# A change to a kernel

A Trainium2 kernel in Tile for eight cores. Each change is traced through the code before it is run; then its result is given, and at the end why.

## The inputs

From the reference program:

~~~python
kernel_name = 'mk_hybrid_d1_jaxref_r8_50ffb7'
~~~

The reference program's inputs, by name, type and shape, before any split over the cores:

~~~text
L0_attn_a_x: bfloat16 [16, 256, 128]
L0_attn_a_Wq: bfloat16 [128, 128]
L0_attn_a_Wk: bfloat16 [128, 128]
L0_attn_a_Wv: bfloat16 [128, 128]
L0_attn_a_Wo: bfloat16 [128, 128]
L0_attn_a_bo: bfloat16 [128]
L0_attn_a_rel_emb: bfloat16 [32, 16]
L0_attn_b_Wq: bfloat16 [128, 1024]
L0_attn_b_Wkv: bfloat16 [128, 2048]
L0_attn_b_Wout: bfloat16 [1024, 128]
L0_attn_b_bout: bfloat16 [128]
L0_ffn_gate_w: bfloat16 [16, 128]
L0_ffn_Wg: bfloat16 [16, 256, 128]
L0_ffn_Wu: bfloat16 [16, 256, 128]
L0_ffn_Wd: bfloat16 [16, 128, 256]
L0_ffn_Ws_g: bfloat16 [256, 128]
L0_ffn_Ws_u: bfloat16 [256, 128]
L0_ffn_Ws_d: bfloat16 [128, 256]
~~~

## The kernel

This version passes the check below.

~~~python
import math
from contextlib import nullcontext
import ml_dtypes
import numpy as np
import concourse.bass as bass
from concourse import mybir
from concourse.ap import AP
F32 = mybir.dt.float32
BF = mybir.dt.bfloat16
FH = mybir.dt.float16
FR = mybir.dt.float32r
U32 = mybir.dt.uint32
ACTF = mybir.ActivationFunctionType
OP = mybir.AluOpType
AX = mybir.AxisListType
PSUM = bass.MemoryType.PSUM
NEG = -1.0e30
def input_shard_spec():
    return {"L0_attn_a_x": (("core_a", "core_b", "hbm"), None, None)}
def _const_arrays():
    cols = {}
    parts = []
    pos = 0
    def put(name, a):
        nonlocal pos
        full = np.zeros((128, a.shape[1]), np.float32)
        full[: a.shape[0]] = a
        cols[name] = (pos, a.shape[1])
        parts.append(full)
        pos += a.shape[1]
    put("ident", np.eye(128, dtype=np.float32))
    put("rev", np.eye(128, dtype=np.float32)[::-1])
    split = pos
    p = np.arange(128)
    put("triu", (p[:, None] <= p[None, :]).astype(np.float32))
    e = np.arange(16)
    put("wmask", np.tile((e[None, None, :] == 4 * np.arange(4)[None, :, None] + (p // 32)[:, None, None]).reshape(128, 64), (1, 1)).astype(np.float32))
    put("slot", np.tile(np.repeat(np.arange(1, 33, dtype=np.float32), 16)[None, :], (128, 1)))
    pair = (p % 32) // 2
    inv = 1.0 / 10000.0 ** (np.arange(0, 32, 2, dtype=np.float64) / 32)
    ang = np.arange(256)[None, :] * inv[pair][:, None]
    put("cos", np.cos(ang))
    put("sin", np.sin(ang) * np.where(p % 2 == 0, -1.0, 1.0)[:, None])
    n = np.arange(384) - 127
    nn = np.maximum(n, 1).astype(np.float32)
    large = 16 + (np.log(nn / np.float32(16)).astype(np.float32) / np.float32(math.log(8.0)) * np.float32(16)).astype(np.int32)
    bucket = np.where(n < 16, np.maximum(n, 0), np.minimum(large, 31))
    oh = np.zeros((33, 384), np.float32)
    for m in range(384):
        if n[m] >= 0:
            oh[bucket[m], m] = 1.0
        else:
            oh[32, m] = NEG
    return np.concatenate(parts, axis=1).astype(ml_dtypes.bfloat16), cols, split, oh.astype(ml_dtypes.bfloat16)
def chain(*gens):
    for g in gens:
        yield from g
def drive(*streams):
    todo = [[t, n, g] for n, (t, g) in enumerate(streams)]
    while todo:
        cur = min(todo, key=lambda e: (e[0], e[1]))
        try:
            cur[0] += next(cur[2])
        except StopIteration:
            todo.remove(cur)
class Gen:
    def __init__(self, tc, ins, outs, pools):
        self.tc, self.nc, self.ins, self.outs = tc, tc.nc, ins, outs
        self.per, self.wk, self.sm, self.ps2, self.ps1, ps0 = pools
        bank = ps0.tile([128, 512], F32, name="bank")
        self.misc = [bank[:, 128 * b : 128 * b + 128] for b in range(2)]
    def mm(self, *a, **k):
        self.last_mm = self.nc.tensor.matmul(*a, **k).ins
        return self.last_mm
    def cst(self, name, rows=128):
        o, w = self.cols[name]
        return self.ct[0:rows, o : o + w]
    def setup(self):
        nc, per, ins = self.nc, self.per, self.ins
        arr, self.cols, cut, buck = _const_arrays()
        xb = per.tile([128, 4, 128], BF, name="xb")
        xs = ins["L0_attn_a_x"][:].rearrange("b (s p) d -> p b s d", p=128)
        self.ct = per.tile([128, arr.shape[1]], BF, name="ct")
        tab = nc.inline_tensor(arr, name="cst_tab")
        btab = nc.inline_tensor(buck, name="cst_bucket")
        bk = per.tile([33, 384], BF, name="bk")
        rel = per.tile([33, 16], BF, name="rel")
        nc.vector.memset(rel[:], 1.0)
        wa = per.tile([128, 4, 128], BF, name="wa")
        self.wa = wa
        nc.sync.dma_start(out=bk[:], in_=btab[:])
        nc.scalar.dma_start(out=rel[0:32, :], in_=ins["L0_attn_a_rel_emb"][:])
        nc.sync.dma_start(out=xb[:, 0:2, :], in_=xs[:, 0])
        nc.sync.dma_start(out=xb[:, 2:4, :], in_=xs[:, 1])
        nc.scalar.dma_start(out=self.ct[:, 0:cut], in_=tab[:, 0:cut])
        nc.scalar.dma_start(out=wa[:, 1, :], in_=ins["L0_attn_a_Wk"][:])
        nc.scalar.dma_start(out=wa[:, 0, :], in_=ins["L0_attn_a_Wq"][:])
        nc.scalar.dma_start(out=wa[:, 2, :], in_=ins["L0_attn_a_Wv"][:])
        self.xb = xb
        self.x = [per.tile([128, 2, 128], F32, name=f"x{b}") for b in range(2)]
        self.den = per.tile([128, 136], F32, name="den")
        self.ones = per.tile([128, 128], BF, name="ones")
        nc.vector.memset(self.ones[:], 1.0)
        self.warm = per.tile([128, 512], BF, name="warm")
        nc.vector.memset(self.warm[:], 1.0)
        self.mhalf = per.tile([128, 2], F32, name="mhalf")
        nc.vector.memset(self.mhalf[:], -0.5)
        self.onesf = per.tile([32, 128], F32, name="onesf")
        nc.vector.memset(self.onesf[:], 1.0)
        self.va = []
        for b in range(2):
            v = per.tile([128, 2, 16, 18], FH, name=f"va{b}")
            nc.vector.memset(v[:], 1.0)
            self.va.append(v)
        self.wkm = per.tile([128, 4, 128], BF, name="wkm")
        nc.vector.memset(self.wkm[:], 0.0)
        for k in range(4):
            nc.vector.tensor_copy(
                self.wkm[:, k].rearrange("p (g k e) -> p g k e", g=4, k=4)[:, :, k, :],
                wa[:, 1, :].rearrange("p (g k e) -> p g k e", g=4, k=4)[:, :, k, :],
            )
        pt = self.ps1.tile([128, 512], F32, name="pj")
        self.mm(pt[0:16, 0:384], lhsT=rel[:], rhs=bk[:], start=True, stop=True)
        tb = per.tile([16, 384], BF, name="tb")
        nc.scalar.copy(tb[:], pt[0:16, 0:384])
        junk = self.ps1.tile([128, 512], F32, name="pj")
        for _ in range(8):
            self.mm(junk[:], lhsT=self.ones[:], rhs=self.warm[:], start=True, stop=True)
        scr = nc.dram_tensor("toeplitz", [16, 384], BF)
        nc.sync.dma_start(out=scr[:], in_=tb[:])
        self.tp = per.tile([128, 16, 256], BF, name="tp")
        for k in range(4):
            nc.sync.dma_start(out=self.tp[:, k:16:4, :], in_=AP(scr, 384 * k, [[1, 128], [384 * 4, 4], [1, 256]]))
        nc.sync.dma_start(out=wa[:, 3, :], in_=ins["L0_attn_a_Wo"][:])
        bias = per.tile([1, 2, 128], BF, name="bias")
        nc.sync.dma_start(out=bias[:, 0, :], in_=ins["L0_attn_a_bo"][:].rearrange("(o d) -> o d", o=1))
        nc.sync.dma_start(out=bias[:, 1, :], in_=ins["L0_attn_b_bout"][:].rearrange("(o d) -> o d", o=1))
        self.bias = bias
        def transposed(name, src, rows, cols):
            t = per.tile([128, cols // 128, rows], BF, name=name)
            nc.sync.dma_start_transpose(out=t[:], in_=src)
            return t
        nc.sync.dma_start(out=self.ct[:, cut:], in_=tab[:, cut:])
        self.gwT = transposed("gwT", ins["L0_ffn_gate_w"][:], 16, 128)
        self.wsg = transposed("wsg", ins["L0_ffn_Ws_g"][:], 256, 128)
        self.wsu = transposed("wsu", ins["L0_ffn_Ws_u"][:], 256, 128)
        self.wg = transposed("wg", ins["L0_ffn_Wg"][:].rearrange("e f d -> (e f) d"), 4096, 128)
        self.wu = transposed("wu", ins["L0_ffn_Wu"][:].rearrange("e f d -> (e f) d"), 4096, 128)
        self.wsd = transposed("wsd", ins["L0_ffn_Ws_d"][:], 128, 256)
        self.wd = transposed("wd", ins["L0_ffn_Wd"][:].rearrange("e d f -> (e d) f"), 2048, 256)
        wq = per.tile([128, 1024], BF, name="wq")
        nc.sync.dma_start(out=wq[:], in_=ins["L0_attn_b_Wq"][:])
        wkv = per.tile([128, 2048], BF, name="wkv")
        nc.sync.dma_start(out=wkv[:], in_=ins["L0_attn_b_Wkv"][:])
        self.wo = per.tile([128, 8, 128], BF, name="wo")
        nc.sync.dma_start(out=self.wo[:], in_=ins["L0_attn_b_Wout"][:].rearrange("(c p) d -> p c d", p=128))
        self.wqk = (wq, wkv)
        self.wv = wkv
    def consts_a(self):
        nc, per = self.nc, self.per
        self.identf = per.tile([128, 128], F32, name="identf")
        nc.vector.tensor_copy(self.identf[:], self.cst("ident"))
    def consts_late(self):
        nc, per = self.nc, self.per
        self.woa = per.tile([128, 128], F32, name="woa")
        nc.gpsimd.tensor_copy(self.woa[:], self.wa[:, 3, :])
        self.identh = per.tile([128, 128], FH, name="identh")
        nc.gpsimd.tensor_copy(self.identh[:], self.cst("ident"))
        self.gwf = per.tile([128, 16], F32, name="gwf")
        self.mean = per.tile([128, 128], BF, name="mean")
        nc.gpsimd.memset(self.mean[:], 1.0 / 128)
    def gate_weights(self):
        nc = self.nc
        with self.tc.issue_after(self.mark):
            pt = self.ps1.tile([128, 512], F32, name="pj")
            self.mm(pt[:, 0:16], lhsT=self.mean[:], rhs=self.gwT[:, 0, :], start=True, stop=True)
        nc.vector.tensor_tensor(self.gwf[:], self.gwT[:, 0, :], pt[:, 0:16], OP.subtract)
    def rope_weights(self):
        nc, per = self.nc, self.per
        self.wrot = per.tile([128, 2, 3, 512], BF, name="wrot")
        with self.tc.issue_after(self.rs_mark):
            self.rope_copies()
    def rope_copies(self):
        nc = self.nc
        for i, w in enumerate(self.wqk):
            w4 = w[:, 0:1024].rearrange("p (h v r two) -> p h v r two", h=16, v=2, two=2)
            o = self.wrot[:, i].rearrange("p v (h r two) -> p v h r two", h=16, two=2)
            nc.gpsimd.tensor_copy(o[:, 0], w4[:, :, 0])
            nc.gpsimd.tensor_copy(o[:, 1, :, :, 0], w4[:, :, 0, :, 1])
            nc.gpsimd.tensor_copy(o[:, 1, :, :, 1], w4[:, :, 0, :, 0])
            nc.gpsimd.tensor_copy(o[:, 2], w4[:, :, 1])
    def load_x(self, b):
        self.nc.vector.tensor_copy(self.x[b][:], self.xb[:, 2 * b : 2 * b + 2, :])
    def stats(self, b, mult=1.0):
        nc, sm = self.nc, self.sm
        x = self.x[b]
        st = sm.tile([128, 2, 6], F32, name="st")
        mv = sm.tile([128, 2, 2], F32, name="mv")
        for s in range(2):
            d = nc.vector.bn_stats(out=st[:, s, :], in_=x[:, s, :])
        for s in range(2):
            d = nc.vector.bn_aggr(out=mv[:, s, :], in_=st[:, s, :])
        ve = sm.tile([128, 2], F32, name="ve")
        nc.vector.tensor_scalar(ve[:], mv[:, :, 1], scalar1=1e-5, scalar2=mult, op0=OP.add, op1=OP.mult)
        rs = sm.tile([128, 2], F32, name="rs")
        d = nc.gpsimd.tensor_tensor(rs[:], ve[:], self.mhalf[:], OP.pow)
        return mv, rs
    def norm(self, b, dtype, mult=1.0, eng=None, st=None):
        nc, wk = self.nc, self.wk
        x = self.x[b]
        mv, rs = st or self.stats(b, mult)
        xn = wk.tile([128, 2, 128], dtype, name="xn" if dtype == F32 else "xnh")
        for s in range(2):
            (eng or nc.vector).tensor_scalar(xn[:, s, :], x[:, s, :], scalar1=mv[:, s, 0:1], scalar2=rs[:, s : s + 1], op0=OP.subtract, op1=OP.mult)
        return xn
    def flip(self, xn):
        pt = self.ps1.tile([128, 512], F32, name="pj")
        for s in range(2):
            self.nc.tensor.transpose(pt[:, s * 128 : s * 128 + 128], in_=xn[:, s, :], identity=self.identf[:])
        return pt[:, 0:256]
    def transpose_to(self, dst, srcs, copy, dtype=BF):
        pt = self.ps1.tile([128, 1024], dtype, name="pj")
        n = len(srcs) * 128
        for i, s in enumerate(srcs):
            self.nc.tensor.transpose(pt[:, i * 128 : i * 128 + 128], in_=s, identity=self.identh[:] if dtype == FH else self.cst("ident"))
        copy(dst, pt[:, 0:n])
    def row_max_neg(self, mx):
        nc = self.nc
        nm = self.sm.tile([128, 2, 16], BF, name="nm")
        nc.vector.tensor_scalar(nm[:], mx[:], scalar1=-1.0, scalar2=None, op0=OP.mult)
        pt = self.ps1.tile([128, 1024], BF, name="pj")
        for qt in range(2):
            nc.tensor.transpose(pt[0:16, qt * 128 : qt * 128 + 128], in_=nm[:, qt, :], identity=self.cst("ident"))
        o = self.wk.tile([128, 256], BF, name="nmT")
        nc.vector.memset(o[:], 0.0)
        nc.vector.tensor_copy(o[0:16, :], pt[0:16, 0:256])
        return o
    def pick(self, h):
        return self.cst("ident")[:, h : h + 1].to_broadcast([128, 128])
    def check(self, flag):
        nc, sm = self.nc, self.sm
        cl = self.wk.tile([128, 136], F32, name="cl", tag="den")
        nc.vector.tensor_scalar(cl[:, 0:64], self.den[:, 0:64], scalar1=1e-25, scalar2=1e3, op0=OP.max, op1=OP.min)
        nc.vector.tensor_scalar(cl[:, 64:136], self.den[:, 64:136], scalar1=1e-25, scalar2=1e25, op0=OP.max, op1=OP.min)
        nc.vector.tensor_tensor(cl[:], cl[:], self.den[:], OP.not_equal)
        bad = sm.tile([128, 1], BF, name="bad")
        nc.vector.tensor_reduce(out=bad[:], in_=cl[:], axis=AX.X, op=OP.max)
        pt = self.ps1.tile([128, 512], F32, name="pj")
        self.mm(pt[0:1, 0:1], lhsT=bad[:], rhs=self.ones[:, 0:1], start=True, stop=True)
        nc.vector.tensor_copy(flag, pt[0:1, 0:1])
    def bias_a(self, sc, h0, mark=None):
        nc = self.nc
        rev = self.cst("rev")
        with self.tc.issue_after(mark) if mark else nullcontext():
            for gg in range(2):
                h = h0 + 4 * gg
                self.mm(sc[:, gg, 0:256], lhsT=rev, rhs=self.tp[:, h, :], start=True, stop=False, skip_group_check=True)
                self.mm(sc[:, gg, 256:384], lhsT=rev, rhs=self.tp[:, h, 0:128], start=False, stop=False, skip_group_check=True)
    def attn_a(self, b, safe):
        nc, wk, sm = self.nc, self.wk, self.sm
        x, va = self.x[b], self.va[b]
        xT = self.flip(self.norm(b, F32, mult=8 ** 0.5))
        hi = wk.tile([128, 256], BF, name="hi")
        lo = wk.tile([128, 256], BF, name="lo")
        nc.scalar.copy(hi[:], xT)
        nc.vector.tensor_tensor(lo[:], xT, hi[:], OP.subtract)
        hl = (hi, lo)
        yield 3.5
        pq = self.ps1.tile([128, 512], F32, name="pj")
        for k in range(2):
            self.mm(pq[:, 0:256], lhsT=self.wa[:, 0, :], rhs=hl[k][:], start=k == 0, stop=k == 1)
        qT = wk.tile([128, 256], FR, name="qT")
        nc.vector.tensor_copy(qT[:], pq[:, 0:256])
        pk = self.ps2.tile([128, 4, 256], F32, name="sc")
        for t in range(4):
            for k in range(2):
                last = self.mm(pk[:, t, :], lhsT=self.wkm[:, t, :], rhs=hl[k][:], start=k == 0, stop=k == 1)
        self.mark = last
        pv = self.ps1.tile([128, 512], F32, name="pj")
        for s in range(2):
            for kk in range(2):
                self.mm(pv[:, s * 128 : s * 128 + 128], lhsT=hl[kk][:, s * 128 : s * 128 + 128], rhs=self.wa[:, 2, :], start=kk == 0, stop=kk == 1)
        pv4 = pv[:, 0:256].rearrange("p (s h e) -> p s h e", s=2, h=16)
        nc.scalar.activation(va[:, :, :, 0:8], pv4, ACTF.Copy, scale=8 ** 0.25)
        nc.vector.scalar_tensor_tensor(out=va[:, :, :, 8:16], in0=pv4, scalar=8 ** 0.25, in1=va[:, :, :, 0:8], op0=OP.mult, op1=OP.subtract)
        km = wk.tile([128, 4, 256], FR, name="km")
        for half in range(2):
            nc.scalar.copy(km[:, 2 * half : 2 * half + 2], pk[:, 2 * half : 2 * half + 2])
        yield 2.0
        rev = self.cst("rev")
        nmT = None
        if safe:
            mx = sm.tile([128, 2, 16], F32, name="mx")
            for qt in range(2):
                nk = 128 * (qt + 1)
                for k in range(4):
                    for gp in range(2):
                        sc = self.ps2.tile([128, 2, 512], F32, name="sc")
                        for gg in range(2):
                            g = 2 * gp + gg
                            h = 4 * g + k
                            for kt in range(qt + 1):
                                o = (qt - kt) * 128
                                self.mm(sc[:, gg, kt * 128 : kt * 128 + 128], lhsT=self.tp[:, h, o : o + 128], rhs=rev, start=True, stop=False, skip_group_check=True)
                                self.mm(sc[:, gg, kt * 128 : kt * 128 + 128], lhsT=qT[32 * g : 32 * g + 32, qt * 128 : qt * 128 + 128], rhs=km[32 * g : 32 * g + 32, k, kt * 128 : kt * 128 + 128], start=False, stop=True, skip_group_check=True)
                        h0 = 8 * gp + k
                        nc.vector.tensor_reduce(out=mx[:, qt, h0 : h0 + 5 : 4], in_=sc[:, :, 0:nk], axis=AX.X, op=OP.max)
            nmT = self.row_max_neg(mx)
        pT = wk.tile([128, 16, 384], FH, name="pTa", tag="pT")
        av = []
        def weigh(k, gp):
            if not av:
                av.extend(self.ps1.tile([128, 512], F32, name="pj") for _ in range(2))
            for h in (8 * gp + k, 8 * gp + k + 4):
                for qt in range(2):
                    for kt in range(qt + 1):
                        o = qt * 128 if kt == 0 else 256
                        self.mm(av[qt][:, h * 18 : h * 18 + 17], lhsT=pT[:, h, o : o + 128], rhs=va[:, kt, h, 0:17], start=kt == 0, stop=kt == qt, skip_group_check=True)
        for k in range(4):
            for gp in range(2):
                sc = self.ps2.tile([128, 2, 512], F32, name="sc")
                h0 = 8 * gp + k
                if k == 0:
                    self.bias_a(sc, h0, self.mark)
                else:
                    self.bias_a(sc, h0)
                for gg in range(2):
                    h = h0 + 4 * gg
                    if safe:
                        self.mm(sc[:, gg, 0:256], lhsT=self.pick(h), rhs=nmT[:], start=False, stop=False, skip_group_check=True)
                        self.mm(sc[:, gg, 256:384], lhsT=self.pick(h), rhs=nmT[:, 128:256], start=False, stop=False, skip_group_check=True)
                for kt in range(2):
                    for gg in range(2):
                        r = 32 * (2 * gp + gg)
                        o = sc[:, gg, 0:256] if kt == 0 else sc[:, gg, 256:384]
                        last = self.mm(o, lhsT=km[r : r + 32, k, kt * 128 : kt * 128 + 128], rhs=qT[r : r + 32, kt * 128 : 256], start=False, stop=kt == 1, skip_group_check=True)
                nc.scalar.activation(pT[:, h0 : h0 + 5 : 4, :], sc[:, :, 0:384], ACTF.Exp)
                self.mark = last
                if (k, gp) != (0, 0):
                    weigh(k if gp else k - 1, 1 - gp)
                yield 0.9
        rl = self.den[:, b * 32 : b * 32 + 32].rearrange("p (q h o) -> p q h o", q=2, o=1)
        at = wk.tile([128, 2, 128], F32, name="at")
        weigh(3, 1)
        for qt in range(2):
            av4 = av[qt][:, 0:288].rearrange("p (h e) -> p h e", e=18)
            nc.vector.reciprocal(rl[:, qt], av4[:, :, 16:17])
            a4 = at[:, qt].rearrange("p (h e) -> p h e", e=8)
            nc.vector.tensor_reduce(out=a4, in_=av4[:, :, 0:16].rearrange("p h (k e) -> p h e k", k=2), axis=AX.X, op=OP.add)
            nc.vector.tensor_tensor(a4, a4, rl[:, qt].to_broadcast([128, 16, 8]), OP.mult)
            yield 0.9
        aTp = self.flip(at)
        aT = wk.tile([128, 256], F32, name="aT")
        nc.scalar.copy(aT[:], aTp)
        po = self.ps1.tile([128, 512], F32, name="pj")
        for s in range(2):
            self.mm(po[:, s * 128 : s * 128 + 128], lhsT=aT[:, s * 128 : s * 128 + 128], rhs=self.woa[:], start=True, stop=False)
            self.mm(po[:, s * 128 : s * 128 + 128], lhsT=self.ones[0:1, :], rhs=self.bias[:, 0, :], start=False, stop=True)
        nc.vector.tensor_tensor(x[:].rearrange("p s d -> p (s d)"), x[:].rearrange("p s d -> p (s d)"), po[:, 0:256], OP.add)
        yield 1.5
    def attn_b(self, b, safe, after=None):
        nc, wk, sm = self.nc, self.wk, self.sm
        x = self.x[b]
        xn = self.norm(b, FH)
        xt = wk.tile([128, 256], FH, name="xt")
        self.transpose_to(xt[:], [xn[:, s, :] for s in range(2)], nc.vector.tensor_copy, FH)
        yield 3.0
        o, _ = self.cols["cos"]
        cs = self.ct[:, o : o + 512]
        rot = wk.tile([128, 4, 2, 256], FH, name="rot")
        pas = wk.tile([128, 4, 2, 256], FH, name="pas")
        vb = wk.tile([128, 2, 1024], FH, name="vb")
        pT = wk.tile([128, 16, 512], BF, name="pTb", tag="pT")
        att = wk.tile([128, 2, 1024], FH, name="att")
        aT = wk.tile([128, 8, 256], FH, name="aTb", tag="att")
        rl = self.den[:, 64 + b * 32 : 96 + b * 32].rearrange("p (q h o) -> p q h o", q=2, o=1)
        def keys(t):
            sc = self.ps2.tile([128, 2, 512], F32, name="sc")
            for i in range(2):
                for v in range(2):
                    self.mm(sc[:, i, v * 256 : v * 256 + 256], lhsT=self.wrot[:, i, v, t * 128 : t * 128 + 128], rhs=xt[:], start=True, stop=True)
            pp = self.ps1.tile([128, 512], F32, name="pj")
            for i in range(2):
                self.mm(pp[:, i * 256 : i * 256 + 256], lhsT=self.wrot[:, i, 2, t * 128 : t * 128 + 128], rhs=xt[:], start=True, stop=True)
            tmp = wk.tile([128, 2, 512], FH, name="tmp")
            nc.vector.tensor_tensor(tmp[:], sc[:], cs.unsqueeze(1).to_broadcast([128, 2, 512]), OP.mult)
            (nc.vector if t == 0 else nc.gpsimd).tensor_tensor(rot[:, t, :, :], tmp[:, :, 0:256], tmp[:, :, 256:512], OP.add)
            nc.scalar.copy(pas[:, t].rearrange("p i q -> p (i q)"), pp[:])
        def scores(t):
            scs = [self.ps2.tile([128, 2, 512], F32, name="sc") for _ in range(2)]
            for kt in range(2):
                for i, src in enumerate((pas, rot)):
                    for hh in range(4):
                        r = 32 * hh
                        self.mm(scs[hh // 2][:, hh % 2, kt * 256 : kt * 256 + 256], lhsT=src[r : r + 32, t, 1, kt * 128 : kt * 128 + 128], rhs=src[r : r + 32, t, 0, :], start=i == 0, stop=i == 1 and not safe, skip_group_check=True)
            for j, sc in enumerate(scs):
                hp = 2 * t + j
                if safe:
                    for kt in range(2):
                        for hh in range(2):
                            self.mm(sc[:, hh, kt * 256 : kt * 256 + 256], lhsT=self.pick(2 * hp + hh), rhs=nmT[:], start=False, stop=True, skip_group_check=True)
                nc.scalar.activation(pT[:, 2 * hp : 2 * hp + 2, :], sc[:], ACTF.Exp, scale=0.125)
        def values(c):
            for s in range(2):
                pv = self.ps1.tile([128, 512], F32, name="pj")
                self.mm(pv[:], lhsT=xt[:, s * 128 : s * 128 + 128], rhs=self.wv[:, 1024 + c * 512 : 1536 + c * 512], start=True, stop=True)
                (nc.scalar.copy if s == 0 else nc.vector.tensor_copy)(vb[:, s, c * 512 : c * 512 + 512], pv[:])
        def weigh(qt, c):
            av = self.ps1.tile([128, 512], F32, name="pj")
            for hh in range(8):
                h = 8 * c + hh
                for kt in range(2):
                    self.mm(av[:, hh * 64 : hh * 64 + 64], lhsT=pT[:, h, kt * 256 + qt * 128 : kt * 256 + qt * 128 + 128], rhs=vb[:, kt, h * 64 : h * 64 + 64], start=kt == 0, stop=kt == 1, skip_group_check=True)
            nc.vector.tensor_tensor(att[:, qt, c * 512 : c * 512 + 512].rearrange("p (h e) -> p h e", e=64), av[:].rearrange("p (h e) -> p h e", e=64), rl[:, qt, 8 * c : 8 * c + 8, :].to_broadcast([128, 8, 64]), OP.mult)
        def sums(c):
            lp = self.misc[b][:, 100:116]
            for qt in range(2):
                for hh in range(8):
                    for kt in range(2):
                        self.mm(lp[:, qt * 8 + hh : qt * 8 + hh + 1], lhsT=pT[:, 8 * c + hh, kt * 256 + qt * 128 : kt * 256 + qt * 128 + 128], rhs=self.ones[:, 0:1], start=kt == 0, stop=kt == 1, skip_group_check=True)
            nc.vector.reciprocal(rl[:, :, 8 * c : 8 * c + 8, 0], lp[:, 0:16].rearrange("p (q h) -> p q h", q=2))
        def turn(qt, c):
            self.transpose_to(aT[:, 4 * c : 4 * c + 4, qt * 128 : qt * 128 + 128], [att[:, qt, (4 * c + i) * 128 : (4 * c + i) * 128 + 128] for i in range(4)], nc.scalar.copy, FH)
        nmT = None
        if safe:
            for t in range(4):
                keys(t)
            mx = sm.tile([128, 2, 16], F32, name="mx")
            for qt in range(2):
                for hp in range(8):
                    sc = self.ps2.tile([128, 2, 512], F32, name="sc")
                    for hh in range(2):
                        h = 2 * hp + hh
                        t, r = h // 4, 32 * (h % 4)
                        for i, src in enumerate((rot, pas)):
                            self.mm(sc[:, hh, 0:256], lhsT=src[r : r + 32, t, 0, qt * 128 : qt * 128 + 128], rhs=src[r : r + 32, t, 1, :], start=i == 0, stop=i == 1, skip_group_check=True)
                    nc.vector.tensor_reduce(out=mx[:, qt, 2 * hp : 2 * hp + 2], in_=sc[:, :, 0:256], axis=AX.X, op=OP.max)
            nmT = self.row_max_neg(mx)
        else:
            keys(0)
            yield 1.7
        for t in range(4):
            if t < 3 and not safe:
                keys(t + 1)
                yield 0.4
            scores(t)
            yield 0.9
            if t < 2:
                values(t)
            yield 0.9
            if t == 2:
                sums(0)
                weigh(0, 0)
                yield 0.3
                weigh(1, 0)
                yield 0.3
            if t == 3:
                turn(0, 0)
                turn(1, 0)
        sums(1)
        if after:
            after()
        yield 0.8
        for qt in range(2):
            weigh(qt, 1)
            yield 0.8
            turn(qt, 1)
            yield 0.5
        po = self.ps1.tile([128, 2, 128], F32, name="pj")
        for s in range(2):
            for h in range(2):
                self.mm(po[64 * h : 64 * h + 64, s, :], lhsT=self.identf[:, s:128:2], rhs=x[:, h, :], start=True, stop=False, skip_group_check=True, tile_position=(0, 64 * h))
            for c in range(8):
                self.mm(po[:, s, :], lhsT=aT[:, c, s:256:2], rhs=self.wo[:, c, :], start=False, stop=False, skip_group_check=True)
            self.mm(po[:, s, :], lhsT=self.ones[0:1, :], rhs=self.bias[:, 1, :], start=False, stop=True, skip_group_check=True)
        nc.vector.tensor_copy(x[:], po[:])
        yield 1.5
    def front(self, b, n, safe):
        nc, wk, sm = self.nc, self.wk, self.sm
        x = self.x[b]
        pt = self.flip(x)
        xtf = wk.tile([128, 256], F32, name="xtf")
        nc.scalar.copy(xtf[:], pt)
        mv, rs = self.stats(b)
        pl = self.misc[b]
        for s in range(2):
            self.mm(pl[:, s * 16 : s * 16 + 16], lhsT=xtf[:, s * 128 : s * 128 + 128], rhs=self.gwf[:], start=True, stop=True)
        lg = pl[:, 0:32].rearrange("p (s e) -> p s e", s=2)
        xn = self.norm(b, FH, st=(mv, rs), eng=nc.gpsimd)
        if b == 0:
            self.ex = sm.tile([128, 2, 2, 16], F32, name="ex")
            self.xn = [None, None]
        ex = self.ex[:, :, b]
        self.xn[b] = xn
        k = 128 + 4 * n + b
        if safe:
            mx = sm.tile([128, 2, 1], F32, name="lmx")
            nc.vector.tensor_reduce(out=mx[:, :, 0], in_=lg, axis=AX.X, op=OP.max)
            nc.vector.tensor_tensor(ex, lg, mx[:].to_broadcast([128, 2, 16]), OP.subtract)
            lg = ex
        for s in range(2):
            nc.scalar.activation(ex[:, s], lg[:, s], ACTF.Exp, scale=rs[:, s : s + 1], accum_out=self.den[:, k + 2 * s : k + 2 * s + 1])
        yield 3.0
    def route(self, n, after=None):
        nc, wk, sm = self.nc, self.wk, self.sm
        k = 128 + 4 * n
        rsu = sm.tile([128, 4, 1], F32, name="rsu")
        nc.vector.reciprocal(rsu[:, :, 0], self.den[:, k : k + 4])
        pr = sm.tile([128, 2, 32], F32, name="pr")
        nc.vector.tensor_tensor(pr[:].rearrange("p s (b e) -> p (s b) e", b=2), self.ex[:].rearrange("p s b e -> p (s b) e"), rsu[:].to_broadcast([128, 4, 16]), OP.mult)
        prh = sm.tile([128, 2, 32], FH, name="prh")
        self.rs_mark = nc.gpsimd.tensor_copy(prh[:], pr[:]).ins
        if after:
            after()
        pt = self.ps1.tile([128, 512], F32, name="pj")
        for s in range(2):
            nc.tensor.transpose(pt[0:32, s * 128 : s * 128 + 128], in_=pr[:, s, :], identity=self.identf[:])
        vals = sm.tile([32, 32], F32, name="vals")
        cur = pt[0:32, 0:256]
        for r in range(4):
            v8 = vals[:, 8 * r : 8 * r + 8]
            nc.vector.max(out=v8, in_=cur)
            if r < 3:
                nxt = wk.tile([32, 256], F32, name=f"tk{r}", tag="tk")
                nc.vector.match_replace(out=nxt[:], in_to_replace=v8, in_values=cur, imm_value=-1.0)
                cur = nxt[:]
        dg = sm.tile([32, 32], F32, name="dg")
        nc.vector.tensor_scalar(dg[:], self.identf[0:32, 0:32], scalar1=vals[:, 31:32], scalar2=None, op0=OP.mult)
        pm = self.misc[0][:, 32:64]
        self.mm(pm, lhsT=self.onesf[:], rhs=dg[:], start=True, stop=True)
        ms = sm.tile([128, 2, 32], BF, name="ms")
        nc.vector.tensor_tensor(ms[:], pr[:], pm.unsqueeze(1).to_broadcast([128, 2, 32]), OP.is_ge)
        pp = self.misc[1][:, 32:96]
        self.mm(pp[:, 0:32], lhsT=self.cst("triu"), rhs=ms[:, 0, :], start=True, stop=True)
        self.mm(pp[:, 32:64], lhsT=self.ones[:], rhs=ms[:, 0, :], start=True, stop=False)
        self.mm(pp[:, 32:64], lhsT=self.cst("triu"), rhs=ms[:, 1, :], start=False, stop=True)
        ps = sm.tile([128, 2, 32], BF, name="ps")
        nc.vector.tensor_tensor(ps[:], pp.rearrange("p (s e) -> p s e", s=2), ms[:], OP.mult)
        self.ps, self.prh = ps, prh
    def expert(self, b, out=None):
        nc, wk, sm = self.nc, self.wk, self.sm
        x, xn = self.x[b], self.xn[b]
        ps, prh = self.ps[:, :, 16 * b : 16 * b + 16], self.prh[:, :, 16 * b : 16 * b + 16]
        xt = wk.tile([128, 256], FH, name="xt")
        self.transpose_to(xt[:], [xn[:, s, :] for s in range(2)], nc.scalar.copy, FH)
        oh = wk.tile([128, 2, 32, 16], BF, name="oh")
        sl = self.cst("slot").rearrange("p (c e) -> p c e", e=16)
        for s in range(2):
            d = nc.vector.tensor_tensor(oh[:, s], ps[:, s, :].unsqueeze(1).to_broadcast([128, 32, 16]), sl, OP.is_equal)
        pg = self.ps1.tile([128, 512], F32, name="pj")
        for s in range(2):
            self.mm(pg[:], lhsT=xn[:, s, :], rhs=oh[:, s].rearrange("p c e -> p (c e)"), start=s == 0, stop=s == 1)
        xg = wk.tile([128, 16, 32], FH, name="xg")
        nc.scalar.copy(xg[:], pg[:].rearrange("p (c e) -> p e c", e=16))
        pw = self.misc[b][:, 96:100]
        for g in range(4):
            for s in range(2):
                for j in range(4):
                    e = 4 * g + j
                    self.mm(pw[32 * j : 32 * j + 32, g : g + 1], lhsT=oh[:, s, :, e], rhs=prh[:, s, e : e + 1], start=s == 0, stop=s == 1, skip_group_check=True, tile_position=(0, 32 * j))
        iw = sm.tile([128, 4], F32, name="iw")
        nc.vector.tensor_copy(iw[:], pw[:, 0:4])
        yield 2.0
        def pair(ws, rhs_of, n_e, name):
            a = self.ps1.tile([128, 512], F32, name="pj")
            u = self.ps1.tile([128, 512], F32, name="pj")
            for o, w in ((a, ws[0]), (u, ws[1])):
                for col, lhs, rhs, wd in rhs_of(w):
                    self.mm(o[:, col : col + wd], lhsT=lhs, rhs=rhs, start=True, stop=True)
            gl = wk.tile([128, 512], FH, name="gl")
            nc.scalar.activation(gl[:], a[:], ACTF.Gelu)
            return gl, u
        hs = wk.tile([128, 512], FH, name="hs")
        gl, u = pair((self.wsg, self.wsu), lambda w: [(f * 256, w[:, 0, f * 128 : f * 128 + 128], xt[:], 256) for f in range(2)], 0, "s")
        nc.vector.tensor_tensor(hs[:], gl[:], u[:], OP.mult)
        hT = wk.tile([128, 2, 512], FH, name="hT")
        for c in range(2):
            gl, u = pair((self.wg, self.wu), lambda w: [((e % 8) * 64 + f * 32, w[:, 0, e * 256 + f * 128 : e * 256 + f * 128 + 128], xg[:, e, :], 32) for e in range(8 * c, 8 * c + 8) for f in range(2)], 8, "r")
            nc.vector.tensor_tensor(hT[:, c, :], gl[:], u[:], OP.mult)
            if c == 0:
                ohT = wk.tile([128, 2, 4, 128], BF, name="ohT")
                pt = self.ps1.tile([128, 2, 4, 128], BF, name="pj")
                for s in range(2):
                    for g in range(4):
                        for j in range(4):
                            nc.tensor.transpose(pt[32 * j : 32 * j + 32, s, g, :], in_=oh[:, s, :, 4 * g + j], identity=self.cst("ident"), tile_position=(0, 32 * j))
                nc.scalar.copy(ohT[:], pt[:])
        yield 4.5
        eo = wk.tile([128, 4, 128], FH, name="eo")
        for c in range(2):
            pe = self.ps1.tile([128, 2, 128], F32, name="pj")
            for gi in range(2):
                g = 2 * c + gi
                for f in range(2):
                    for j in range(4):
                        e = 4 * g + j
                        o = (e % 8) * 64 + f * 32
                        self.mm(pe[32 * j : 32 * j + 32, gi, :], lhsT=hT[:, c, o : o + 32], rhs=self.wd[:, f, e * 128 : e * 128 + 128], start=f == 0, stop=f == 1, skip_group_check=True, tile_position=(0, 32 * j))
            nc.vector.tensor_tensor(eo[:, 2 * c : 2 * c + 2, :], pe[:], iw[:, 2 * c : 2 * c + 2].unsqueeze(2).to_broadcast([128, 2, 128]), OP.mult)
        yield 2.0
        py = self.ps1.tile([128, 512], F32, name="pj")
        for s in range(2):
            o = py[:, s * 128 : s * 128 + 128]
            for f in range(2):
                self.mm(o, lhsT=hs[:, f * 256 + s * 128 : f * 256 + s * 128 + 128], rhs=self.wsd[:, f, :], start=f == 0, stop=False)
            for g in range(4):
                self.mm(o, lhsT=ohT[:, s, g, :], rhs=eo[:, g, :], start=False, stop=g == 3)
        dst = x[:].rearrange("p s d -> p (s d)") if out is None else out
        nc.vector.tensor_tensor(dst, x[:].rearrange("p s d -> p (s d)"), py[:, 0:256], OP.add)
        yield 1.5
def kernel(tc, ins, outs):
    nc = tc.nc
    with (
        tc.tile_pool(name="per", bufs=1) as per,
        tc.tile_pool(name="wk", bufs=2) as wk,
        tc.tile_pool(name="sm", bufs=4) as sm,
        tc.tile_pool(name="ps2", bufs=2, space=PSUM) as ps2,
        tc.tile_pool(name="ps1", bufs=3, space=PSUM) as ps1,
        tc.tile_pool(name="ps0", bufs=1, space=PSUM) as ps0,
    ):
        g = Gen(tc, ins, outs, (per, wk, sm, ps2, ps1, ps0))
        mine = [per.tile([128, 256], BF, name=f"mine{b}") for b in range(2)]
        every = [per.tile([128, 8, 256], BF, name=f"every{b}") for b in range(2)]
        flag = per.tile([1, 1], mybir.dt.int32, name="flag")
        groups = [list(range(8))]
        o = outs[0][:].rearrange("(r b) (p s) d -> b p r (s d)", r=8, s=2)
        def gather(b):
            with tc.collective(replica_groups=groups, shared_outs=[every[b][:]], sems=1) as cc:
                (recv,) = cc.sems
                cc.remote_dma_broadcast_einops(every[b][:], mine[b][:], remote_sem=recv, repeat="R p f -> S p R f")
                cc.wait_inc(recv, 16, acquire=[every[b][:]])
            for k in range(2):
                (nc.sync, nc.scalar)[k].dma_start(out=o[b][:, 4 * k : 4 * k + 4], in_=every[b][:, 4 * k : 4 * k + 4])
        def pre(b):
            yield from g.attn_a(b, False)
            if b == 0:
                g.gate_weights()
            yield from g.front(b, 0, False)
        def mid(b):
            yield from g.expert(b)
            yield from g.attn_b(b, False, after=ready)
            yield from g.front(b, 1, False)
        seen = []
        def ready():
            seen.append(1)
            if len(seen) == 3:
                g.check(flag[:])
        with tc.manual_schedule(engines={mybir.EngineType.SP}):
            g.setup()
            g.consts_a()
            g.load_x(0)
            g.load_x(1)
            g.consts_late()
            drive((0.0, pre(0)), (4.0, pre(1)))
            g.route(0)
            g.rope_weights()
            drive((0.0, mid(0)), (4.0, mid(1)))
            g.route(1, after=ready)
            drive((0.0, g.expert(0, mine[0][:])), (4.0, g.expert(1, mine[1][:])))
        bad = nc.values_load(flag[:], min_val=0, max_val=128)
        with tc.If(bad != 0):
            g.load_x(0)
            g.load_x(1)
            drive((0.0, chain(g.attn_a(0, True), g.attn_a(1, True), g.front(0, 0, True), g.front(1, 0, True))))
            g.route(0)
            drive((0.0, chain(g.expert(0), g.expert(1), g.attn_b(0, True), g.attn_b(1, True), g.front(0, 1, True), g.front(1, 1, True))))
            g.route(1)
            drive((0.0, chain(g.expert(0, mine[0][:]), g.expert(1, mine[1][:]))))
        gather(0)
        gather(1)
~~~

## The check

Each version is built for the chip and then run in the instruction-level simulator with its race detector on. The run must end, and the outputs must be finite and agree with the reference within bounds. A version can fail by a data race, a semaphore race, a deadlock, NaN or inf, wrong values, a read of memory that it has not written, or a refusal by the build. The simulator fills memory that was never written with NaN and refuses most reads of bytes that still belong to an earlier tile. Tile gives a tile its slot at its first write; tiles of one tag take their slots in the order in which the code first writes them, while other ready work may be reordered; a deadlock over slots is found when the kernel is built.

## Change 1, to the kernel above

~~~diff
--- before.py
+++ after.py
@@ -645,7 +645,7 @@
             seen.append(1)
             if len(seen) == 3:
                 g.check(flag[:])
-        with tc.manual_schedule(engines={mybir.EngineType.SP}):
+        with tc.manual_schedule(engines={mybir.EngineType.SP, mybir.EngineType.PE}):
             g.setup()
             g.consts_a()
             g.load_x(0)
~~~

### Trace

1. The diff has one hunk. It alters `tc.manual_schedule(engines={mybir.EngineType.SP})` to include `mybir.EngineType.PE`. The block spans `g.setup()` to the last `drive` before `nc.values_load`. No shape, index, operand or semaphore line changes. What it touches is the order of TensorE instructions, and through that order the PSUM tags `pj` (`ps1`, `bufs=3`) and `sc` (`ps2`, `bufs=2`).

2. Meaning of the line. The body of `manual_schedule` is not printed. The name and its engine set indicate that a listed engine keeps the order of the code, while an unlisted one is reordered by Tile. Before the change TensorE could be reordered, with `issue_after(self.mark)` adding a few edges. After it, matmuls and transposes are issued in the order in which `drive` runs the generators. So a matmul stuck on a slot holds every later one.

3. Do the `issue_after` edges oppose code order? `self.mark = last` is always assigned before the later `bias_a(sc, h0, self.mark)`, and `gate_weights` likewise names an earlier matmul. `rs_mark` concerns gpsimd copies. All of these edges point backwards in the code, so they close without a cycle.

4. PSUM supply. `sc` is 4 KiB per partition, two banks, times 2 slots = 4 banks. `pj` is one bank times 3 = 3 banks; `bank` is 1. The total is 8 of 8, so there is no fourth `pj` slot.

5. Which `pj` tiles live across a `yield`? In `attn_a`, `av.extend(self.ps1.tile([128, 512], F32, name="pj") for _ in range(2))` runs at the first `weigh`, which is in loop trip 1, `(k,gp)=(0,1)`. Both tiles are written by every later `weigh`, up to `weigh(3, 1)` after the loop, and are then read by `nc.vector.reciprocal` and `tensor_reduce`. One stream therefore holds two of the three slots through trips 1 to 7 and the tail. The question is whether the two streams overlap there.

6. Running `drive((0.0, pre(0)), (4.0, pre(1)))` by hand:
   - Stream 0 runs its first part (3.5) and its projections (5.5).
   - Stream 1 at 4.0 runs its first part (7.5).
   - Stream 0 runs trip 0 at 5.5, trip 1 at 6.4 (its `av` pair is first written), and trip 2 at 7.3 (to 8.2).
   - Stream 1 at 7.5 runs its projections (9.5). `pq` and `pv` share the one remaining slot in turn: `pq` is freed by the DVE copy into `qT`, and `pv` by the `va` writes. Neither needs a later matmul, so this passes.
   - Stream 0 runs trip 3 at 8.2 and trip 4 at 9.1 (to 10.0).
   - Stream 1 runs trip 0 at 9.5 (10.4). Stream 0 runs trip 5 at 10.0 (10.9).
   - Stream 1 at 10.4 runs trip 1 and calls its first `weigh(0, 0)`.

7. State at that call: stream 0 still has trips 6 and 7 (10.9 and 11.8) and the tail with `weigh(3, 1)` (12.7) to come, so its `av[0]` and `av[1]` are both held. Stream 1's first matmul, `h=0, qt=0`, writes its `av[0]` and takes the third slot. The next, `qt=1, kt=0`, writes its `av[1]` and needs a fourth live `pj`. Of the three in use, stream 1's own `av[0]` is needed until its tail, and stream 0's pair until the DVE reads after `weigh(3, 1)`.

8. Can the wait be met? Releasing stream 0's pair needs its trips 6 and 7 and `weigh(3, 1)`, all of them TensorE work later in the code than the blocked matmul. With reordering this work overtakes: stream 0's remaining score and value matmuls need `sc` slots and the `av` it already owns, and no new `pj` before `self.flip(at)`. That explains how the earlier version passes with four `av` tiles over three slots. With TensorE pinned to code order nothing overtakes, and the matmul waits on a release that depends on matmuls behind it. The cycle is closed.

9. Remaining places. `attn_b.weigh`, `keys`, `pair` and `turn` open and drain their `pj` tiles inside one generator segment, with at most two or three live. `scores` holds two `sc` tiles, both drained by Exp in the same segment. The `If` branch is outside the block. No second fault is evident, and data order remains with Tile's semaphores.

10. Weighing: the fault in steps 6 to 8 is fixed by the code's order, not by timing, and is met while slots are assigned at the build. The only reservation is the unprinted body of `manual_schedule`. The forecast is a deadlock over the `pj` slots, at stream 1's first write of `av[1]`.

Verdict before the run: it deadlocks (chance of passing: 5 in 100).

### Result

The version deadlocked.

~~~text
concourse.bass_interp.DeadlockException: Deadlock detected!
Tile pj_413 (needed by I-415, InstMatmult from kernel.py::73) is waiting for a slot of tag 'pj' (without tag= or offset=, a tile's tag is its name) of pool 'ps1' (bufs=3); all of that tag's slots are held by pj_295, pj_296, pj_412.
If the tiles on a line above must be live at the same time, raise bufs= for their tag or give some of them another tag.
Core 0, ins I-416, InstMatmult from kernel.py::73 deadlocked waiting for instruction I-415, InstMatmult from kernel.py::73 to start in instruction I-416
Core 0, ins I-417, InstMatmult from kernel.py::73 deadlocked waiting for instruction I-416, InstMatmult from kernel.py::73 to start in instruction I-417
~~~

## Trying a fix

Steps 7 and 8 found this fault. The message fits them: `pj_413` is likely stream 1's `av[1]`, `pj_412` its `av[0]`, and `pj_295` and `pj_296` stream 0's pair. A repair can let stream 0 finish with its pair before stream 1's `weigh(0, 0)`.

~~~diff
--- before.py
+++ after.py
@@ -652,5 +652,5 @@
             g.load_x(1)
             g.consts_late()
-            drive((0.0, pre(0)), (4.0, pre(1)))
+            drive((0.0, pre(0)), (8.0, pre(1)))
             g.route(0)
             g.rope_weights()
~~~

Stream 1's first `weigh` moves to 14.4, after stream 0's last `av` read at 13.6; the later `flip`, `po` and `gate_weights` tiles share the third slot. PSUM stays at 8 banks. The remaining risk is `mid`: `att` and `aTb` share two slots, so stream 1's first two weighed `pj` tiles may wait there. Stream 0 then needs only one `pj` at a time up to `turn(1, 1)`, which frees its `att`. That should pass. Chance of passing: 84 in 100.

The patched version passed the check.

The run confirms that a start of 8.0 for stream 1 removes the cycle, and that the `att` and `aTb` slots close none; it ran in the simulator, not on a chip. The patch cures the fault and keeps PE pinned. It gives up part of the interleaving of `pre(0)` and `pre(1)` in the code's order. Putting the two through `chain` would also part the pairs, untested here and with no interleaving at all.

## Why change 1 failed

The deciding rule comes from the message and the code's order: on an engine held to code order, a tile's first write cannot wait for a slot whose release needs work that stands later on that same engine.

Before the change TensorE was not listed in `tc.manual_schedule`, so stream 0's later matmuls could overtake the blocked one and finish with their `av` pair. With PE listed, that work must stand first in the code's order, which here follows from the start times and yields given to `drive`.

On a chip. The build stops while the instructions are being ordered, so no program exists and nothing reaches a chip.

The trace in hindsight. Steps 6 to 8 decided it, and they hold: a recount of the `drive` times gives the same values, and the blocked matmul is likely the `qt=1, kt=0` one that step 7 named. Step 2 rested on the unprinted body of `manual_schedule`; the run fits its reading that a listed engine keeps code order. Step 9 passed over `att` and `aTb`, which share two slots, so a `pj` tile of `attn_b.weigh` may stay held past its segment while its DVE read waits for an `att` slot. The first run stopped before it could test that; the patched version passed with those lines unchanged.

To carry over. When an engine is pinned to code order while two interleaved generators hold tiles of one tag across a yield, replay the interleaving by hand and count the live tiles against `bufs`. Where the count exceeds it, check whether the release needs instructions later on the pinned engine.
